# A change to a kernel

A Trainium2 kernel in raw Bass for eight cores. Each change is traced through the code before it is run; then its result is given, and at the end why.

## The inputs

From the reference program:

~~~python
kernel_name = 'mk_seq_preln_d1_jaxref_2048_1e8b78'
def setup_inputs(seed: int = 0):
    np.random.seed(seed)
    _w = jnp.asarray
    def _L0_attn_setup():
        import jax, jax.numpy as jnp
        import numpy as np
        B, S, D, H, DK, DL, DR = (2, 2048, 2048, 16, 128, 512, 64)
        EPS = 1e-06
        def _rmsnorm(x, w):
            return x * jax.lax.rsqrt(jnp.mean(x * x, axis=-1, keepdims=True) + EPS) * w
        def _rope_tables(seq_len, d):
            quarter = d // 4
            freq = (1.0 / 10000.0) ** jnp.linspace(0.0, 1.0, quarter, dtype=jnp.float32)
            freq = jnp.concatenate([freq, jnp.zeros((quarter,), jnp.float32)])
            theta = jnp.arange(seq_len, dtype=jnp.float32)[:, None] * freq[None, :]
            return (jnp.cos(theta), jnp.sin(theta))
        def _apply_rope(x, cos, sin):
            half = x.shape[-1] // 2
            x1, x2 = (x[..., :half], x[..., half:])
            c = cos[None, None, :, :]
            s = sin[None, None, :, :]
            y1 = x1 * c + x2 * s
            y2 = -x1 * s + x2 * c
            return jnp.concatenate([y1, y2], axis=-1)
        key = jax.random.key(seed)
        ks = jax.random.split(key, 9)
        w = lambda k, sh: jax.random.normal(k, sh, jnp.float32) * 0.02
        return {'x': jax.random.normal(ks[0], (B, S, D), jnp.float32), 'wq': w(ks[1], (D, H * DK)), 'w_kv_down': w(ks[2], (D, DL)), 'w_k_rope': w(ks[3], (DL, H * DR)), 'w_k_nope': w(ks[4], (DL, H * (DK - DR))), 'wv': w(ks[5], (DL, H * DK)), 'wo': w(ks[6], (H * DK, D)), 'q_norm_w': jnp.ones((DK,), jnp.float32), 'k_norm_w': jnp.ones((DK,), jnp.float32)}
    _L0_attn_in = _L0_attn_setup()
    def _L0_ffn_setup():
        import jax, jax.numpy as jnp
        import numpy as np
        D_MODEL = 2048
        D_FF = 8192
        BATCH = 4
        SEQ = 2048
        MAX_EXP = 4
        NUM_BITS = 8
        C_CHUNKS = 2
        SCALE = 0.1
        def _pow2_ternary(key, out_dim, in_dim, max_exp):
            k1, k2 = jax.random.split(key)
            t = jax.random.randint(k1, (out_dim, in_dim), -1, 2).astype(jnp.float32)
            e = jax.random.randint(k2, (out_dim, in_dim), 0, max_exp + 1).astype(jnp.float32)
            return t * jnp.exp2(-e)
        def _lookup_act(h):
            total_bits = NUM_BITS * C_CHUNKS
            qmax = 2 ** (total_bits - 1) - 1
            qmin = -2 ** (total_bits - 1)
            q = jnp.clip(jnp.round(h / SCALE), qmin, qmax)
            return jax.nn.gelu(q * SCALE)
        key = jax.random.key(seed)
        kx, k1, k2 = jax.random.split(key, 3)
        x = jax.random.normal(kx, (BATCH, SEQ, D_MODEL), dtype=jnp.float32)
        W1 = _pow2_ternary(k1, D_FF, D_MODEL, MAX_EXP)
        W2 = _pow2_ternary(k2, D_MODEL, D_FF, MAX_EXP)
        return {'x': x, 'W1': W1, 'W2': W2}
    _L0_ffn_in = _L0_ffn_setup()
    _d = {
        "L0_attn_x": _L0_attn_in["x"],
        "L0_attn_wq": _L0_attn_in["wq"],
        "L0_attn_w_kv_down": _L0_attn_in["w_kv_down"],
        "L0_attn_w_k_rope": _L0_attn_in["w_k_rope"],
        "L0_attn_w_k_nope": _L0_attn_in["w_k_nope"],
        "L0_attn_wv": _L0_attn_in["wv"],
        "L0_attn_wo": _L0_attn_in["wo"],
        "L0_attn_q_norm_w": _L0_attn_in["q_norm_w"],
        "L0_attn_k_norm_w": _L0_attn_in["k_norm_w"],
        "L0_ffn_W1": _L0_ffn_in["W1"],
        "L0_ffn_W2": _L0_ffn_in["W2"],
    }
    _x0 = _d["L0_attn_x"]
    _d["L0_attn_x"] = jax.random.normal(jax.random.fold_in(jax.random.key(seed), 1), (8, 2048, 2048), dtype=_x0.dtype)
    del _x0
    return _d
~~~

## The kernel

This version passes the check below. Parts that the changes do not touch are left out, as marked.

~~~python
import contextlib
import numpy as np
import concourse.bass as bass
import concourse.mybir as mybir
from concourse.alu_op_type import AluOpType as OP
from concourse.bass_utils import run_bass_kernel_spmd
F32 = mybir.dt.float32
BF16 = mybir.dt.bfloat16
AF = mybir.ActivationFunctionType
AX = mybir.AxisListType.X
S, D, H, DK, DL, DFF = 2048, 2048, 16, 128, 512, 8192
M32 = float(np.float32(1.5 * 2 ** 23))
M64 = float(1.5 * 2 ** 52)
PI_LO = float(np.nextafter(np.float32(np.pi), np.float32(0.0)))
INV_2PI = float(np.float32(1.0 / (2.0 * np.pi)))
C2PI_HI = 6.28125
C2PI_LO = float(2.0 * np.pi - 6.28125)
EXP_ROOM = 75.0
LAST = 639
PERM = list(range(0, 16)) + list(range(32, 48)) + list(range(16, 32)) + list(range(48, 128))
FREQ = [float(f) for f in
        np.float32(1.0 / 10000.0) ** np.linspace(0.0, 1.0, 16, dtype=np.float32)]
BASE = 16512
# ... lines 24 to 26 left out
MISC = R34 + 65536
def steps():
    out = []
    for g in range(4):
        for qb in range(4):
            for hh in range(4):
                for kt in range(4 * qb + 4):
                    out.append((g, qb, hh, kt))
    return out
STEPS = steps()
UNIT_END = [n for n, (g, qb, hh, kt) in enumerate(STEPS) if kt == 4 * qb + 3]
def unit_of(n):
    g, qb, hh, kt = STEPS[n]
    return g * 16 + qb * 4 + hh
def diag_of(n):
    g, qb, hh, kt = STEPS[n]
    return kt - 4 * qb
DIAG_UPTO = [sum(1 for m in range(n + 1) if diag_of(m) >= 0) for n in range(640)]
def kb_of(i):
    if i < 4:
        return -27 + 5 * i
    if i < 8:
        return -5 + 5 * (i - 4)
    if i < 16:
        return 15 + 8 * (i - 8)
    return 80 + 9 * (i - 16)
KB = {kb_of(i): i for i in range(64)}
K_SQ, K_V, K_RED, K_RS, K_NORM, K_TR = 1, 3, 4, 5, 8, 11
IT0 = -28
QKV0 = 57
TSEQ = sorted([(kb_of(i) + K_TR, 0, i) for i in range(64)] +
              [(UNIT_END[u] + 6, 1, u) for u in range(64)])
TIDX = {(kind, i): e for e, (it, kind, i) in enumerate(TSEQ)}
TAT = {}
for _e, (_it, _kind, _i) in enumerate(TSEQ):
    TAT.setdefault(_it, []).append((_kind, _i))
QSEQ = [(r // 4, 4 * tb + r % 4) for tb in range(4) for r in range(8)] + \
       [(g, tc) for g in (2, 3) for tc in range(16)]
QEND = [max(n for n in range(64) if QSEQ[n][0] == g) for g in range(4)]
LN_TR = {3: 4, 5: 5, 6: 6, 7: 7, 9: 8, 11: 9, 13: 10, 15: 11, 17: 12, 19: 13, 21: 14, 23: 15}
LN_PREP = {0: 4, 2: 5, 3: 6, 5: 7, 6: 8, 8: 9, 10: 10, 12: 11, 14: 12, 16: 13, 18: 14, 20: 15}
NPRE, NRING = 4, 12
def w_index(tb, part, k):
    return tb * 128 + part * 64 + k
def a_pos(fc):
    if fc < 16:
        return 32 + fc
    if fc < 48:
        return fc - 16
    return fc
def build_nc():
    nc = bass.Bass("TRN2", target_bir_lowering=False)
    def din(name, shape):
        return nc.dram_tensor(name, shape, F32, kind="ExternalInput").ap()
    x_h = din("x", [S, D])
    wkv_h = din("wkvp", [128, 16, 512])
# ... lines 83 to 88 left out
    qw_h = din("qw", [DK, 1])
    kw_h = din("kw", [DK, 1])
    qwr_h = din("qwr", [1, DK])
    kwr_h = din("kwr", [1, DK])
    out_h = nc.dram_tensor("out", [S, D], F32, kind="ExternalOutput").ap()
    w1b_h = nc.dram_tensor("w1b", [64, 128, 2048], BF16, kind="Internal").ap()
    w2b_h = nc.dram_tensor("w2b", [64, 128, 2048], BF16, kind="Internal").ap()
    x2_h = nc.dram_tensor("x2s", [S, D], F32, kind="Internal").ap()
    def sb(name, shape, dt, off):
        return nc.alloc_sbuf_tensor_at(name, [128] + shape, dt, offset=off).ap()
# ... lines 99 to 112 left out
    ln1T = sb("ln1T", [16, 16, 128], BF16, R1)
# ... lines 114 to 119 left out
    latT = sb("latT", [4, 2048], BF16, R34)
    wkv = sb("wkv", [16, 512], BF16, R34 + 16384)
    wk = sb("wk", [4, 2048], BF16, R34 + 16384)
    wq = [sb("wq0", [16, 512], BF16, R34 + 32768), sb("wq1", [16, 512], BF16, R34 + 49152)]
# ... lines 124 to 132 left out
    Z = MISC + 2560
# ... lines 134 to 136 left out
    qn = [sb(f"qn{i}", [4, 128], BF16, Z + 4096 + 1024 * i) for i in range(2)]
    avt = [sb(f"avt{i}", [4, 128], BF16, Z + 4096 + 1024 * i) for i in range(2)]
    rt1 = sb("rt1", [4, 2, 16], F32, Z + 6144)
    rt2 = sb("rt2", [4, 2, 16], F32, Z + 6656)
    ktoka = [sb(f"ktoka{i}", [4, 128], BF16, Z + 7168 + 1024 * i) for i in range(2)]
    ktokb = [sb(f"ktokb{i}", [4, 128], BF16, R34 + 49152 + 1024 * i) for i in range(4)]
    ktok = [ktoka[i % 2] if i < 5 else ktokb[i % 4] for i in range(64)]
    KFREE = [None if i < 2 or 5 <= i < 9 else i - 2 if i < 5 else i - 4 for i in range(64)]
    ksq = sb("ksq", [4, 128], F32, Z + 9216)
    t1 = [sb(f"t1{i}", [512], F32, Z + 2048 * i) for i in range(2)]
    t2 = [sb(f"t2{i}", [512], F32, Z + 4096 + 2048 * i) for i in range(2)]
    V0 = Z + 11264
    sqj = sb("sqj", [4, 128], BF16, V0 + 1056)
# ... lines 150 to 160 left out
    kwc = sb("kwc", [1], F32, V0 + 800)
    qwc = sb("qwc", [1], F32, V0 + 832)
# ... lines 163 to 168 left out
    qwb = sb("qwb", [128], F32, R2 + 12288)
    kwb = sb("kwb", [128], F32, R2 + 12800)
    qkm = sb("qkm", [2], F32, R2 + 13312)
    bnd = sb("bnd", [1], F32, R2 + 13344)
    def view(ap, off, dims):
        return bass.AP(ap.tensor, ap.offset + off, [[ap.ap[0][0], 128]] + dims)
    with contextlib.ExitStack() as stk:
        bank = [stk.enter_context(nc.psum_tensor(f"b{i}", [128, 512], F32))[:, :]
                for i in range(8)]
        bankh = [b.bitcast(BF16) for b in bank]
        def sem(name):
            return stk.enter_context(nc.semaphore(name))
        def sems(name, n):
            return [stk.enter_context(nc.semaphore(f"{name}{i}")) for i in range(n)]
        d_sm = sem("d_sm")
        d_xa = sems("d_xa", 3)
        d_kv = sem("d_kv")
        d_wq = sems("d_wq", 4)
# ... lines 187 to 207 left out
        s_ln = sem("s_ln")
        s_lT = sem("s_lT")
        s_lE = sem("s_lE")
        s_m2 = sem("s_m2")
        s_r2 = sem("s_r2")
        s_n2 = sem("s_n2")
        s_a2 = sem("s_a2")
# ... lines 215 to 217 left out
        s_latE = sem("s_latE")
        s_Q = sem("s_Q")
        s_qss = sem("s_qss")
        s_qsd = sem("s_qsd")
        s_qn = sem("s_qn")
        s_qro = sem("s_qro")
        s_qT = sem("s_qT")
        s_qE = sem("s_qE")
# ... lines 226 to 248 left out
        s_f2E = sem("s_f2E")
        def sync_prog(sy):
            sy.dma_start(out=xa[0], in_=x_h[0:128, :]).then_inc(d_xa[0], 16)
            sy.dma_start(out=qwc, in_=qw_h).then_inc(d_sm, 16)
            sy.dma_start(out=kwc, in_=kw_h).then_inc(d_sm, 16)
            sy.dma_start(out=qwb, in_=bass.AP(qwr_h.tensor, 0, [[0, 128], [1, 128]])
                         ).then_inc(d_sm, 16)
            sy.dma_start(out=kwb, in_=bass.AP(kwr_h.tensor, 0, [[0, 128], [1, 128]])
                         ).then_inc(d_sm, 16)
            for c in range(1, 16):
                if c >= 3:
                    sy.wait_ge(s_ln, c - 2)
                sy.dma_start(out=xa[c % 3], in_=x_h[c * 128:(c + 1) * 128, :]
                             ).then_inc(d_xa[c % 3], 16)
            sy.wait_ge(s_av, 480)
            for c in range(3):
                sy.dma_start(out=xd[c], in_=x_h[c * 128:(c + 1) * 128, :]).then_inc(d_xd[c], 16)
            sy.wait_ge(d_c[0], 128)
            sy.wait_ge(s_av, 640)
            for w in range(NPRE):
                sy.dma_start(out=wpre[w], in_=w1b_h[w]).then_inc(d_wp[w], 16)
            for c in range(16):
                sy.wait_ge(s_woE, 4 * c + 4)
                sy.dma_start(out=x2_h[c * 128:(c + 1) * 128, :], in_=xd[c % 3]
                             ).then_inc(d_xs[c % 3], 16)
                if c + 3 < 16:
                    sy.wait_ge(s_a2, c + 1)
                    sy.wait_ge(d_xs[c % 3], 16 * (c // 3 + 1))
                    sy.dma_start(out=xd[c % 3], in_=x_h[(c + 3) * 128:(c + 4) * 128, :]
                                 ).then_inc(d_xd[c % 3], 16)
            for c in range(3):
                sy.wait_ge(d_xs[c], 16 * len(range(c, 16, 3)))
            sy.wait_ge(s_wo, 64)
            for w in range(NPRE, 512):
                tb, part, k = w // 128, w % 128 // 64, w % 64
                r = w - NPRE
                if tb == 0 and k % 8 == 0:
                    sy.wait_ge(d_c[part * 8 + k // 8], 128)
                if r >= NRING:
                    sy.wait_ge(s_w, w - NRING + 1)
                if part == 1 and k % 16 == 4:
                    dq = k // 16
                    for tcl in range(4):
                        m = (tb * 4 + dq) * 4 + tcl
                        if m >= 8:
                            sy.wait_ge(d_o[m % 8], 16 * (m // 8))
                        row = (tb * 4 + tcl) * 128
                        sy.dma_start(out=xr[m % 8],
                                     in_=x2_h[row:row + 128, dq * 512:(dq + 1) * 512]
                                     ).then_inc(d_xr[m % 8], 16)
                src = (w1b_h if part == 0 else w2b_h)[k]
                sy.dma_start(out=wr[r % NRING], in_=src).then_inc(d_w[r % NRING], 16)
            for i in range(8):
                sy.wait_ge(d_o[i], 16 * 8)
        def gpsimd_prog(g):
            def load_cast(out, in_, sm):
                g.dma_start(out=out, in_=in_, max_dma_last_dim=8192).then_inc(sm, 16)
            def cast_batch(b):
                if b >= 3:
                    g.wait_ge(d_c[b - 3], 128)
                src, dst, k0 = (w1_h, w1b_h, 8 * b) if b < 8 else (w2_h, w2b_h, 8 * (b - 8))
                for k in range(k0, k0 + 8):
                    g.dma_start(out=dst[k], in_=src[k]).then_inc(d_c[b], 16)
            def load_halves(out, in_, sm):
                for p in range(2):
                    load_cast(out[:, 8 * p:8 * p + 8, :], in_[:, 8 * p:8 * p + 8, :], sm)
# ... lines 315 to 328 left out
                            base=0, channel_multiplier=1)
            g.affine_select(tri, tri, pattern=[[1, 128]], compare_op=OP.is_ge, fill=0.0,
                            base=0, channel_multiplier=-1).then_inc(s_cst, 1)
            load_halves(wkv, wkv_h, d_kv)
            g.wait_ge(d_sm, 64)
            g.memset(qwc[0:32, :], 1.0).then_inc(s_cst, 1)
            g.wait_ge(s_ln, 1)
            load_halves(wq[1], wq_h[1], d_wq[1])
            g.wait_ge(s_Q, 12)
            cast_batch(0)
            g.wait_ge(s_Q, 20)
            cast_batch(1)
            g.wait_ge(s_Q, QEND[0] + 1)
            load_halves(wq[0], wq_h[2], d_wq[2])
            g.wait_ge(s_lat, 16)
            load_cast(wk, wk_h, d_wk)
            g.wait_ge(s_Q, QEND[1] + 1)
            load_halves(wq[1], wq_h[3], d_wq[3])
            cast_batch(2)
            g.wait_ge(s_Q, 40)
            cast_batch(3)
            g.wait_ge(s_Q, QEND[2] + 1)
            load_cast(wv, wv_h, d_wv)
            cast_batch(4)
            g.wait_ge(s_Q, 57)
            g.memset(vt[0][:, :, :, 128:129], 1.0).then_inc(s_ones, 1)
            def key_part(it):
                if it - K_SQ in KB:
                    i = KB[it - K_SQ]
                    g.wait_ge(s_kc, i + 1)
                    if i >= 1:
                        g.wait_ge(s_kred, i)
                    g.tensor_tensor(ksq, ktok[i], ktok[i], OP.mult).then_inc(s_ksq, 1)
                if it - K_RS in KB:
                    i = KB[it - K_RS]
                    g.wait_ge(s_kred, i + 1)
                    g.tensor_scalar(kms, kss[i % 2], 128.0 * 1e-6, None, OP.add).then_inc(s_kms, 1)
                    g.wait_ge(s_kms, i + 1)
                    g.tensor_tensor(krs[i % 2], kms, half, OP.pow).then_inc(s_krs, 1)
            for it in range(IT0, 0):
                key_part(it)
            g.wait_ge(s_Q, 64)
            g.memset(vt[1][:, :, :, 128:129], 1.0).then_inc(s_ones, 1)
            for it in range(0, 643):
                key_part(it)
                if it % 48 == 20 and 5 + it // 48 < 16:
                    cast_batch(5 + it // 48)
                if it == 518:
                    g.wait_ge(s_T, TIDX[0, 63] + 1)
                    g.wait_ge(s_V, 64)
                    for q in range(4):
                        load_cast(wo[q], wo_h[q], d_wo[q])
        def rope(v, buf, ct, st, tc):
            xv = view(buf, 0, [[128, 4], [16, 2], [1, 16]])
            v.tensor_tensor(rt1, xv, ct, OP.mult)
            v.tensor_tensor(rt2, xv, st, OP.mult)
            v.drain()
            v.tensor_tensor(buf[:, :, 0:16], rt1[:, :, 0, :], rt2[:, :, 1, :], OP.add)
            return v.tensor_tensor(buf[:, :, 16:32], rt1[:, :, 1, :], rt2[:, :, 0, :], OP.subtract)
        def vector_prog(v):
# ... lines 389 to 407 left out
            def stats(c):
                v.wait_ge(d_xa[c % 3], 16 * (c // 3 + 1))
                for j in range(4):
                    v.bn_stats(bn[c % 2][:, j, :], xa[c % 3][:, 512 * j:512 * j + 512])
                v.drain()
                v.bn_aggr(mv[c % 2], bn[c % 2]).then_inc(s_st, 1)
            def factors(c):
                v.wait_ge(s_sd, c + 1)
                v.reciprocal(rr[c % 2], sd[c % 2])
                v.drain()
                v.scalar_tensor_tensor(nm[c % 2], mv[c % 2][:, 0:1], -1.0, rr[c % 2],
                                       OP.mult, OP.mult).then_inc(s_rn, 1)
            def ln_copy(c):
                for p in range(2):
                    v.wait_ge(s_lT, 2 * c + p + 1)
                    v.tensor_copy(view(ln1T, c * 2048 + p * 1024, [[1, 1024]]), bankh[6 + p]
                                  ).then_inc(s_lE, 1)
            stats(0)
            stats(1)
            factors(0)
# ... lines 428 to 459 left out
            def q_post(n):
                g, tc = QSEQ[n]
                v.wait_ge(s_qsd, n + 1)
                v.reciprocal(qr[n % 2], qsd[n % 2])
                v.drain()
                if n >= 2:
                    v.wait_ge(s_qT, n - 1)
                v.tensor_tensor(qn[n % 2], view(bank[n % 2], 0, [[128, 4], [1, 128]]),
                                view(qr[n % 2], 0, [[1, 4], [0, 128]]), OP.mult).then_inc(s_qn, 1)
                v.drain()
                rope(v, qn[n % 2], view(cq, tc * 32, [[0, 4], [16, 2], [1, 16]]),
                     view(sq, tc * 32, [[0, 4], [16, 2], [1, 16]]), tc).then_inc(s_qro, 1)
            def q_copy(n):
                g, tc = QSEQ[n]
                v.wait_ge(s_qT, n + 1)
                v.tensor_scalar(qT[:, 4 * g:4 * g + 4, tc * 128:(tc + 1) * 128],
                                view(bankh[2 + n % 2], 0, [[128, 4], [1, 128]]), qwc, None,
                                OP.mult).then_inc(s_qE, 1)
            def key_part(it):
                if it - K_RED in KB:
                    i = KB[it - K_RED]
                    g, kt = i // 16, i % 16
                    if g >= 2 and kt == 0:
                        v.wait_ge(s_av, 160 * (g - 1))
                    v.wait_ge(s_V, i + 1)
                    if i == 0:
                        v.wait_ge(s_Q, 57)
                    if i == 16:
                        v.wait_ge(s_Q, 64)
                    v.tensor_copy(vt[g % 2][:, kt, :, 0:128],
                                  view(bank[6], 0, [[128, 4], [1, 128]])).then_inc(s_vE, 1)
                    v.wait_ge(s_ksq, i + 1)
                    v.tensor_reduce(kss[i % 2], ksq, axis=AX, op=OP.add).then_inc(s_kred, 1)
                if it - K_NORM in KB:
                    i = KB[it - K_NORM]
                    v.wait_ge(s_krs, i + 1)
                    v.tensor_tensor(ktok[i], ktok[i],
                                    view(krs[i % 2], 0, [[1, 4], [0, 128]]), OP.mult)
                    v.drain()
                    tc = i % 16
                    rope(v, ktok[i], view(ck, tc * 16, [[0, 4], [0, 2], [1, 16]]),
                         view(sk, tc * 16, [[0, 4], [0, 2], [1, 16]]), tc).then_inc(s_kro, 1)
            def key_copy(i):
                g, kt = i // 16, i % 16
                v.wait_ge(s_T, TIDX[0, i] + 1)
                v.tensor_scalar(kT[g % 2][:, :, kt * 128:(kt + 1) * 128],
                                view(bankh[7], 0, [[128, 4], [1, 128]]), kwc, None,
                                OP.mult).then_inc(s_TE, 1)
            def out_copy(u):
                g, qb, hh = u // 16, u // 4 % 4, u % 4
                v.wait_ge(s_T, TIDX[1, u] + 1)
                v.tensor_copy(qT[:, 4 * g + hh, qb * 512:(qb + 1) * 512], bankh[7][:, 0:512]
                              ).then_inc(s_TE, 1)
            v.wait_ge(s_cst, 2)
            for n in range(64):
                if n in LN_PREP:
                    stats(LN_PREP[n])
                q_post(n)
                if n >= 1:
                    q_copy(n - 1)
                if n in LN_PREP:
                    factors(LN_PREP[n])
                if n in LN_TR:
                    ln_copy(LN_TR[n])
                if n >= QKV0:
                    for it in range(IT0 + 4 * (n - QKV0), IT0 + 4 * (n - QKV0) + 4):
                        key_part(it)
                        for kind, i in TAT.get(it, []):
                            key_copy(i)
            q_copy(63)
            def av_out(u):
                b = 2 + 2 * (u % 2)
                if u >= 2:
                    v.wait_ge(s_T, TIDX[1, u - 2] + 1)
                v.wait_ge(s_av, UNIT_END[u] + 1)
                for p in range(2):
                    v.reciprocal(rl[:, 2 * p:2 * p + 2], view(bank[b + p], 128, [[129, 2]]))
                v.drain()
                for p in range(2):
                    v.tensor_tensor(avt[u % 2][:, 2 * p:2 * p + 2, :],
                                    view(bank[b + p], 0, [[129, 2], [1, 128]]),
                                    view(rl, 2 * p, [[1, 2], [0, 128]]), OP.mult
                                    ).then_inc(s_avE, 1)
            for it in range(0, 644):
                if 1 <= it <= 640 and diag_of(it - 1) >= 0:
                    n = it - 1
                    c0 = 128 * diag_of(n)
                    v.wait_ge(s_exp, n + 1)
# ... lines 548 to 557 left out
            def factors2(c):
                v.wait_ge(s_r2, c + 1)
                v.reciprocal(rr[c % 2], sd[c % 2])
                v.drain()
                v.scalar_tensor_tensor(nm[c % 2], mv[c % 2][:, 0:1], -1.0, rr[c % 2],
                                       OP.mult, OP.mult).then_inc(s_n2, 1)
            def ln_copy2(c):
                for p in range(2):
                    v.wait_ge(s_T2, 2 * c + p + 1)
                    v.tensor_copy(qT[:, 8 * p:8 * p + 8, c * 128:(c + 1) * 128],
                                  view(bankh[6 + p], 0, [[128, 8], [1, 128]])).then_inc(s_E2, 1)
# ... lines 569 to 584 left out
            def f1_out(tb, fc):
                k = tb * 64 + fc
                v.wait_ge(s_w, w_index(tb, 0, fc) + 1)
                v.tensor_scalar(t1[k % 2], bank[4 * (tb % 2) + fc % 4], M32, -M32, OP.add, OP.add
                                ).then_inc(s_f1a, 1)
                v.drain()
                if k >= 2:
                    v.wait_ge(s_gel, k - 1)
                v.tensor_scalar(t2[k % 2], t1[k % 2], 32767.0, -32768.0, OP.min, OP.max
                                ).then_inc(s_f1b, 1)
# ... lines 595 to 608 left out
                        v.tensor_tensor(xr[m % 8], bank[b0 + tcl], xr[m % 8], OP.add
                                        ).then_inc(s_f2E, 1)
        def scalar_prog(s):
            s.wait_ge(s_ang, 1)
            s.activation(tb_s, tb_r, AF.Sin).then_inc(s_sin, 1)
            s.activation(tb_h, tb_r, AF.Sin, scale=0.5).then_inc(s_sin, 1)
            def root(c):
                s.wait_ge(s_st, c + 1)
                s.activation(sd[c % 2], mv[c % 2][:, 1:2], AF.Sqrt, bias=eps1).then_inc(s_sd, 1)
            def apply(c):
                s.wait_ge(s_rn, c + 1)
                if c >= 2:
                    s.wait_ge(s_lT, 2 * (c - 2) + 2)
                s.activation(lna[c % 2], xa[c % 3], AF.Identity, scale=rr[c % 2], bias=nm[c % 2]
                             ).then_inc(s_ln, 1)
            root(0)
            root(1)
            apply(0)
            s.wait_ge(s_bnd, 1)
            s.activation(nb, bnd, AF.Sqrt, scale=128.0).then_inc(s_bsq, 1)
            for c in range(1, 3):
                root(c + 1)
                apply(c)
            apply(3)
            def key_part(it):
                if it in KB:
                    i = KB[it]
                    s.wait_ge(s_K, i + 1)
                    if KFREE[i] is not None:
                        s.wait_ge(s_T, TIDX[0, KFREE[i]] + 1)
                    s.activation(view(ktok[i], 0, [[1, 512]]), bank[6], AF.Copy
                                 ).then_inc(s_kc, 1)
            for n in range(64):
                if n in LN_PREP:
                    root(LN_PREP[n])
                if n < 32 and n % 8 == 4:
                    tb = n // 8
                    for dl in range(4):
                        i = 4 * tb + dl
                        s.wait_ge(s_lat, i + 1)
                        s.activation(latT[:, dl, tb * 512:tb * 512 + 512], bank[4 + i % 2], AF.Copy
                                     ).then_inc(s_latE, 1)
                s.wait_ge(s_Q, n + 1)
                if n >= 2:
                    s.wait_ge(s_qn, n - 1)
                for hh in range(4):
                    a = s.activation(sqj[:, hh, :], bank[n % 2][:, hh * 128:(hh + 1) * 128], AF.Square,
                                     accum_out=qss[n % 2][:, hh:hh + 1])
                a.then_inc(s_qss, 1)
                s.wait_ge(s_qss, n + 1)
                s.activation(qsd[n % 2], qss[n % 2], AF.Sqrt, scale=1.0 / 128.0, bias=epsq
                             ).then_inc(s_qsd, 1)
                if n in LN_PREP:
                    apply(LN_PREP[n])
                if n >= QKV0:
                    for it in range(IT0 + 4 * (n - QKV0), IT0 + 4 * (n - QKV0) + 4):
                        key_part(it)
            s.wait_ge(s_nb, 1)
            for it in range(0, 643):
                if it <= LAST:
                    c0 = 128 * max(diag_of(it), 0)
                    s.wait_ge(s_S, it + 1)
# ... lines 671 to 694 left out
        def tensor_prog(t):
            def ln_t(c):
                t.wait_ge(s_ln, c + 1)
                for p in range(2):
                    if c >= 1:
                        t.wait_ge(s_lE, 2 * (c - 1) + p + 1)
                    for i in range(8):
                        dc = 8 * p + i
                        tr = t.transpose(bankh[6 + p][:, i * 128:(i + 1) * 128],
                                         lna[c % 2][:, dc * 128:(dc + 1) * 128], ident)
                    tr.then_inc(s_lT, 1)
            def latent(tb, dl):
                i = tb * 4 + dl
                if i >= 2:
                    t.wait_ge(s_latE, i - 1)
                for dc in range(16):
                    mm = t.matmul(bank[4 + i % 2], wkv[:, dc, dl * 128:(dl + 1) * 128],
                                  ln1T[:, 4 * tb:4 * tb + 4, dc, :],
                                  start=(dc == 0), stop=(dc == 15))
                mm.then_inc(s_lat, 1)
            def q_mm(n):
                g, tc = QSEQ[n]
                if tc == 0:
                    t.wait_ge(d_wq[g], 32)
                if g == 0:
                    t.wait_ge(s_lE, 2 * tc + 2)
                if n >= 2:
                    t.wait_ge(s_qn, n - 1)
                for dc in range(16):
                    mm = t.matmul(bank[n % 2], ln1T[:, tc, dc, :], wq[g % 2][:, dc, :],
                                  start=(dc == 0), stop=(dc == 15))
                mm.then_inc(s_Q, 1)
            def q_t(n):
                t.wait_ge(s_qro, n + 1)
                if n >= 2:
                    t.wait_ge(s_qE, n - 1)
                for hh in range(4):
                    tr = t.transpose(bankh[2 + n % 2][:, hh * 128:(hh + 1) * 128],
                                     qn[n % 2][:, hh, :], ident)
                tr.then_inc(s_qT, 1)
            def key_part(it):
                if it in KB:
                    i = KB[it]
                    if i == 0:
                        t.wait_ge(d_wk, 16)
                        t.wait_ge(s_latE, 16)
                        t.wait_ge(s_lE, 32)
                    else:
                        t.wait_ge(s_vE, i)
                    g, kt = i // 16, i % 16
                    for dl in range(4):
                        mm = t.matmul(bank[6], latT[:, dl, kt * 128:(kt + 1) * 128],
                                      wk[:, dl, g * 512:(g + 1) * 512],
                                      start=(dl == 0), stop=(dl == 3))
                    mm.then_inc(s_K, 1)
                if it - K_V in KB:
                    i = KB[it - K_V]
                    if i == 0:
                        t.wait_ge(d_wv, 16)
                    t.wait_ge(s_kc, i + 1)
                    g, kt = i // 16, i % 16
                    for dl in range(4):
                        mm = t.matmul(bank[6], latT[:, dl, kt * 128:(kt + 1) * 128],
                                      wv[:, dl, g * 512:(g + 1) * 512],
                                      start=(dl == 0), stop=(dl == 3))
                    mm.then_inc(s_V, 1)
            def key_t(i):
                e = TIDX[0, i]
                if e >= 1:
                    t.wait_ge(s_TE, e)
                t.wait_ge(s_kro, i + 1)
                for hh in range(4):
                    tr = t.transpose(bankh[7][:, hh * 128:(hh + 1) * 128], ktok[i][:, hh, :],
                                     ident)
                tr.then_inc(s_T, 1)
            def out_t(u):
                t.wait_ge(s_TE, TIDX[1, u])
                t.wait_ge(s_avE, 2 * u + 2)
                for qc in range(4):
                    tr = t.transpose(bankh[7][:, qc * 128:(qc + 1) * 128], avt[u % 2][:, qc, :],
                                     ident)
                tr.then_inc(s_T, 1)
            t.wait_ge(s_cst, 1)
            for c in range(4):
                ln_t(c)
            for n in range(64):
                q_mm(n)
                if n in LN_TR:
                    ln_t(LN_TR[n])
                if n >= 1:
                    q_t(n - 1)
                if n < 32 and n % 8 == 3:
                    if n == 3:
                        t.wait_ge(d_kv, 32)
                    for dl in range(4):
                        latent(n // 8, dl)
                if n >= QKV0:
                    for it in range(IT0 + 4 * (n - QKV0), IT0 + 4 * (n - QKV0) + 4):
                        key_part(it)
                        for kind, i in TAT.get(it, []):
                            key_t(i)
            q_t(63)
            t.wait_ge(s_qE, 64)
            t.wait_ge(s_ones, 2)
            def score(n):
                g, qb, hh, kt = STEPS[n]
                c0 = 128 * max(diag_of(n), 0)
                if hh == 0 and kt >= 4 * qb:
                    t.wait_ge(s_TE, TIDX[0, 16 * g + kt] + 1)
                if n >= 2:
                    t.wait_ge(s_exp, n - 1)
                t.matmul(bank[n % 2][:, c0:512], kT[g % 2][:, hh, kt * 128:(kt + 1) * 128],
                         qT[:, 4 * g + hh, qb * 512 + c0:(qb + 1) * 512],
                         start=True, stop=True).then_inc(s_S, 1)
            def weigh(n):
                g, qb, hh, kt = STEPS[n]
                u, j = unit_of(n), diag_of(n)
                b = 2 + 2 * (u % 2)
                if kt == 0 and u >= 2:
                    t.wait_ge(s_avE, 2 * (u - 2) + 2)
                if hh == 0 and kt >= 4 * qb:
                    t.wait_ge(s_vE, 16 * g + kt + 1)
                if j >= 0:
                    t.wait_ge(s_msk, DIAG_UPTO[n])
                else:
                    t.wait_ge(s_exp, n + 1)
                for qc in range(max(j, 0), 4):
                    mm = t.matmul(bank[b + qc // 2][:, (qc % 2) * 129:(qc % 2) * 129 + 129],
                                  pt[n % 4][:, qc * 128:(qc + 1) * 128], vt[g % 2][:, kt, hh, :],
                                  start=(kt == 0 and qc % 2 == 0), stop=(j == qc and qc % 2 == 1))
                mm.then_inc(s_av, 1)
            for it in range(0, 644):
                if it <= LAST:
                    score(it)
                key_part(it)
                for kind, i in TAT.get(it, []):
                    if kind == 0:
                        key_t(i)
# ... lines 833 to 869 left out
            def wait_weight(w):
                if w < NPRE:
                    t.wait_ge(d_wp[w], 16)
                    return wpre[w]
                r = w - NPRE
                t.wait_ge(d_w[r % NRING], 16 * (r // NRING + 1))
                return wr[r % NRING]
# ... lines 877 to 892 left out
            def f2_bank_free(tb, dq, tcl):
                if dq == 0:
                    if tb == 0:
                        t.wait_ge(s_E2, 32)
                    else:
                        t.wait_ge(s_f2E, ((tb - 1) * 4 + 3) * 4 + tcl + 1)
                elif dq == 1:
                    t.wait_ge(s_f1a, tb * 64 + 61 + tcl)
                else:
                    t.wait_ge(s_f2E, (tb * 4 + dq - 2) * 4 + tcl + 1)
# ... lines 903 to 906 left out
                def one(fs, tcl):
                    fc = fq * 4 + fs
                    if fc == 0:
                        f2_bank_free(tb, dq, tcl)
                    if dq == 0 and tcl == 0:
                        t.wait_ge(s_gel, tb * 64 + fc + 1)
                    col = a_pos(fc)
                    return t.matmul(bank[b0 + tcl], act[:, col, tcl * 128:(tcl + 1) * 128],
                                    wt[:, fs * 512:(fs + 1) * 512],
                                    start=(fc == 0), stop=(fc == 63))
# ... lines 917 to 942 left out
_NC_CACHE = None
def kernel(L0_attn_x, L0_attn_wq, L0_attn_w_kv_down, L0_attn_w_k_rope,
# ... lines 945 to 949 left out
    wq = np.asarray(L0_attn_wq, dtype=f32).reshape(D, H, DK)[:, :, PERM].reshape(D, H * DK)
    wkv = np.asarray(L0_attn_w_kv_down, dtype=f32)
# ... lines 952 to 971 left out
    if _NC_CACHE is None:
        _NC_CACHE = build_nc()
# ... lines 974 to 978 left out
~~~

## The check

Each version is built for the chip and then run in the instruction-level simulator with its race detector on. The run must end, and the outputs must be finite and agree with the reference within bounds. A version can fail by a data race, a semaphore race, a deadlock, NaN or inf, wrong values, a read of memory that it has not written, or a refusal by the build. The simulator fills memory that was never written with NaN and refuses most reads of bytes that still belong to an earlier tile.

## Change 1, to the kernel above

~~~diff
--- before.py
+++ after.py
@@ -43,18 +43,25 @@
     return kt - 4 * qb
 DIAG_UPTO = [sum(1 for m in range(n + 1) if diag_of(m) >= 0) for n in range(640)]
 def kb_of(i):
-    if i < 4:
-        return -27 + 5 * i
+    if i < 6:
+        return (-26, -22, -18, -14, -6, -2)[i]
     if i < 8:
-        return -5 + 5 * (i - 4)
+        return 4 + 5 * (i - 6)
     if i < 16:
         return 15 + 8 * (i - 8)
     return 80 + 9 * (i - 16)
 KB = {kb_of(i): i for i in range(64)}
-K_SQ, K_V, K_RED, K_RS, K_NORM, K_TR = 1, 3, 4, 5, 8, 11
+K_SQ, K_V, K_RED, K_RS = 1, 2, 3, 4
+def k_norm(i):
+    return kb_of(i) + (6 if i < 6 else 8)
+def k_tr(i):
+    return kb_of(i) + (8 if i < 6 else 11)
+NORM_AT = {k_norm(i): i for i in range(64)}
 IT0 = -28
 QKV0 = 57
-TSEQ = sorted([(kb_of(i) + K_TR, 0, i) for i in range(64)] +
+def its_of(n):
+    return range(IT0 + 4 * (n - QKV0), IT0 + 4 * (n - QKV0) + 4)
+TSEQ = sorted([(k_tr(i), 0, i) for i in range(64)] +
               [(UNIT_END[u] + 6, 1, u) for u in range(64)])
 TIDX = {(kind, i): e for e, (it, kind, i) in enumerate(TSEQ)}
 TAT = {}
@@ -63,6 +70,14 @@
 QSEQ = [(r // 4, 4 * tb + r % 4) for tb in range(4) for r in range(8)] + \
        [(g, tc) for g in (2, 3) for tc in range(16)]
 QEND = [max(n for n in range(64) if QSEQ[n][0] == g) for g in range(4)]
+TILES = []
+for _n in range(64):
+    TILES.append(("q", _n))
+    if _n < 32 and _n % 8 == 3:
+        TILES += [("l", _n // 8 * 4 + _d) for _d in range(4)]
+TPOS = {x: m for m, x in enumerate(TILES)}
+QBANK = [(0, 1, 4, 5)[TPOS["q", n] % 4] for n in range(64)]
+LBANK = [(0, 1, 4, 5)[TPOS["l", i] % 4] for i in range(16)]
 LN_TR = {3: 4, 5: 5, 6: 6, 7: 7, 9: 8, 11: 9, 13: 10, 15: 11, 17: 12, 19: 13, 21: 14, 23: 15}
 LN_PREP = {0: 4, 2: 5, 3: 6, 5: 7, 6: 8, 8: 9, 10: 10, 12: 11, 14: 12, 16: 13, 18: 14, 20: 15}
 NPRE, NRING = 4, 12
@@ -140,8 +155,8 @@
     rt2 = sb("rt2", [4, 2, 16], F32, Z + 6656)
     ktoka = [sb(f"ktoka{i}", [4, 128], BF16, Z + 7168 + 1024 * i) for i in range(2)]
     ktokb = [sb(f"ktokb{i}", [4, 128], BF16, R34 + 49152 + 1024 * i) for i in range(4)]
-    ktok = [ktoka[i % 2] if i < 5 else ktokb[i % 4] for i in range(64)]
-    KFREE = [None if i < 2 or 5 <= i < 9 else i - 2 if i < 5 else i - 4 for i in range(64)]
+    ktok = [ktoka[i % 2] if i < 6 else ktokb[i % 4] for i in range(64)]
+    KFREE = [None if i < 2 or 6 <= i < 10 else i - 2 if i < 6 else i - 4 for i in range(64)]
     ksq = sb("ksq", [4, 128], F32, Z + 9216)
     t1 = [sb(f"t1{i}", [512], F32, Z + 2048 * i) for i in range(2)]
     t2 = [sb(f"t2{i}", [512], F32, Z + 4096 + 2048 * i) for i in range(2)]
@@ -208,6 +223,7 @@
         s_ln = sem("s_ln")
         s_lT = sem("s_lT")
         s_lE = sem("s_lE")
+        s_lF = sem("s_lF")
         s_m2 = sem("s_m2")
         s_r2 = sem("s_r2")
         s_n2 = sem("s_n2")
@@ -249,12 +265,6 @@
         s_f2E = sem("s_f2E")
         def sync_prog(sy):
             sy.dma_start(out=xa[0], in_=x_h[0:128, :]).then_inc(d_xa[0], 16)
-            sy.dma_start(out=qwc, in_=qw_h).then_inc(d_sm, 16)
-            sy.dma_start(out=kwc, in_=kw_h).then_inc(d_sm, 16)
-            sy.dma_start(out=qwb, in_=bass.AP(qwr_h.tensor, 0, [[0, 128], [1, 128]])
-                         ).then_inc(d_sm, 16)
-            sy.dma_start(out=kwb, in_=bass.AP(kwr_h.tensor, 0, [[0, 128], [1, 128]])
-                         ).then_inc(d_sm, 16)
             for c in range(1, 16):
                 if c >= 3:
                     sy.wait_ge(s_ln, c - 2)
@@ -329,27 +339,32 @@
                             base=0, channel_multiplier=1)
             g.affine_select(tri, tri, pattern=[[1, 128]], compare_op=OP.is_ge, fill=0.0,
                             base=0, channel_multiplier=-1).then_inc(s_cst, 1)
-            load_halves(wkv, wkv_h, d_kv)
             g.wait_ge(d_sm, 64)
             g.memset(qwc[0:32, :], 1.0).then_inc(s_cst, 1)
-            g.wait_ge(s_ln, 1)
+            g.wait_ge(d_wq[0], 32)
+            load_halves(wkv, wkv_h, d_kv)
+            g.wait_ge(d_kv, 32)
             load_halves(wq[1], wq_h[1], d_wq[1])
-            g.wait_ge(s_Q, 12)
+            g.wait_ge(s_Q, 8)
             cast_batch(0)
+            g.wait_ge(s_Q, 14)
+            cast_batch(1)
             g.wait_ge(s_Q, 20)
-            cast_batch(1)
+            cast_batch(2)
             g.wait_ge(s_Q, QEND[0] + 1)
             load_halves(wq[0], wq_h[2], d_wq[2])
             g.wait_ge(s_lat, 16)
             load_cast(wk, wk_h, d_wk)
             g.wait_ge(s_Q, QEND[1] + 1)
             load_halves(wq[1], wq_h[3], d_wq[3])
-            cast_batch(2)
-            g.wait_ge(s_Q, 40)
+            g.wait_ge(s_Q, 34)
             cast_batch(3)
+            g.wait_ge(s_Q, 41)
+            cast_batch(4)
             g.wait_ge(s_Q, QEND[2] + 1)
             load_cast(wv, wv_h, d_wv)
-            cast_batch(4)
+            g.wait_ge(s_Q, 51)
+            cast_batch(5)
             g.wait_ge(s_Q, 57)
             g.memset(vt[0][:, :, :, 128:129], 1.0).then_inc(s_ones, 1)
             def key_part(it):
@@ -371,8 +386,8 @@
             g.memset(vt[1][:, :, :, 128:129], 1.0).then_inc(s_ones, 1)
             for it in range(0, 643):
                 key_part(it)
-                if it % 48 == 20 and 5 + it // 48 < 16:
-                    cast_batch(5 + it // 48)
+                if it % 46 == 20 and 6 + it // 46 < 16:
+                    cast_batch(6 + it // 46)
                 if it == 518:
                     g.wait_ge(s_T, TIDX[0, 63] + 1)
                     g.wait_ge(s_V, 64)
@@ -418,10 +433,8 @@
                 v.scalar_tensor_tensor(nm[c % 2], mv[c % 2][:, 0:1], -1.0, rr[c % 2],
                                        OP.mult, OP.mult).then_inc(s_rn, 1)
             def ln_copy(c):
-                for p in range(2):
-                    v.wait_ge(s_lT, 2 * c + p + 1)
-                    v.tensor_copy(view(ln1T, c * 2048 + p * 1024, [[1, 1024]]), bankh[6 + p]
-                                  ).then_inc(s_lE, 1)
+                v.wait_ge(s_lT, 2 * c + 1)
+                v.tensor_copy(view(ln1T, c * 2048, [[1, 1024]]), bankh[6]).then_inc(s_lE, 1)
             stats(0)
             stats(1)
             factors(0)
@@ -464,7 +477,7 @@
                 v.drain()
                 if n >= 2:
                     v.wait_ge(s_qT, n - 1)
-                v.tensor_tensor(qn[n % 2], view(bank[n % 2], 0, [[128, 4], [1, 128]]),
+                v.tensor_tensor(qn[n % 2], view(bank[QBANK[n]], 0, [[128, 4], [1, 128]]),
                                 view(qr[n % 2], 0, [[1, 4], [0, 128]]), OP.mult).then_inc(s_qn, 1)
                 v.drain()
                 rope(v, qn[n % 2], view(cq, tc * 32, [[0, 4], [16, 2], [1, 16]]),
@@ -490,8 +503,8 @@
                                   view(bank[6], 0, [[128, 4], [1, 128]])).then_inc(s_vE, 1)
                     v.wait_ge(s_ksq, i + 1)
                     v.tensor_reduce(kss[i % 2], ksq, axis=AX, op=OP.add).then_inc(s_kred, 1)
-                if it - K_NORM in KB:
-                    i = KB[it - K_NORM]
+                if it in NORM_AT:
+                    i = NORM_AT[it]
                     v.wait_ge(s_krs, i + 1)
                     v.tensor_tensor(ktok[i], ktok[i],
                                     view(krs[i % 2], 0, [[1, 4], [0, 128]]), OP.mult)
@@ -510,27 +523,32 @@
                 v.wait_ge(s_T, TIDX[1, u] + 1)
                 v.tensor_copy(qT[:, 4 * g + hh, qb * 512:(qb + 1) * 512], bankh[7][:, 0:512]
                               ).then_inc(s_TE, 1)
+            def key_steps(its):
+                for it in its:
+                    key_part(it)
+                    for kind, i in TAT.get(it, []):
+                        key_copy(i)
             v.wait_ge(s_cst, 2)
             for n in range(64):
                 if n in LN_PREP:
                     stats(LN_PREP[n])
+                if n >= QKV0:
+                    key_steps(its_of(n)[0:2])
                 q_post(n)
-                if n >= 1:
-                    q_copy(n - 1)
+                if n >= 2:
+                    q_copy(n - 2)
                 if n in LN_PREP:
                     factors(LN_PREP[n])
                 if n in LN_TR:
                     ln_copy(LN_TR[n])
                 if n >= QKV0:
-                    for it in range(IT0 + 4 * (n - QKV0), IT0 + 4 * (n - QKV0) + 4):
-                        key_part(it)
-                        for kind, i in TAT.get(it, []):
-                            key_copy(i)
-            q_copy(63)
+                    key_steps(its_of(n)[2:4])
             def av_out(u):
                 b = 2 + 2 * (u % 2)
                 if u >= 2:
                     v.wait_ge(s_T, TIDX[1, u - 2] + 1)
+                else:
+                    v.wait_ge(s_qT, 64)
                 v.wait_ge(s_av, UNIT_END[u] + 1)
                 for p in range(2):
                     v.reciprocal(rl[:, 2 * p:2 * p + 2], view(bank[b + p], 128, [[129, 2]]))
@@ -541,6 +559,8 @@
                                     view(rl, 2 * p, [[1, 2], [0, 128]]), OP.mult
                                     ).then_inc(s_avE, 1)
             for it in range(0, 644):
+                if it < 2:
+                    q_copy(62 + it)
                 if 1 <= it <= 640 and diag_of(it - 1) >= 0:
                     n = it - 1
                     c0 = 128 * diag_of(n)
@@ -609,6 +629,12 @@
                         v.tensor_tensor(xr[m % 8], bank[b0 + tcl], xr[m % 8], OP.add
                                         ).then_inc(s_f2E, 1)
         def scalar_prog(s):
+            s.dma_start(out=qwc, in_=qw_h).then_inc(d_sm, 16)
+            s.dma_start(out=kwc, in_=kw_h).then_inc(d_sm, 16)
+            s.dma_start(out=qwb, in_=bass.AP(qwr_h.tensor, 0, [[0, 128], [1, 128]])
+                        ).then_inc(d_sm, 16)
+            s.dma_start(out=kwb, in_=bass.AP(kwr_h.tensor, 0, [[0, 128], [1, 128]])
+                        ).then_inc(d_sm, 16)
             s.wait_ge(s_ang, 1)
             s.activation(tb_s, tb_r, AF.Sin).then_inc(s_sin, 1)
             s.activation(tb_h, tb_r, AF.Sin, scale=0.5).then_inc(s_sin, 1)
@@ -621,15 +647,24 @@
                     s.wait_ge(s_lT, 2 * (c - 2) + 2)
                 s.activation(lna[c % 2], xa[c % 3], AF.Identity, scale=rr[c % 2], bias=nm[c % 2]
                              ).then_inc(s_ln, 1)
+            def ln_copy(c):
+                s.wait_ge(s_lT, 2 * c + 2)
+                s.activation(view(ln1T, c * 2048 + 1024, [[1, 1024]]), bankh[7], AF.Copy
+                             ).then_inc(s_lF, 1)
             root(0)
             root(1)
             apply(0)
             s.wait_ge(s_bnd, 1)
             s.activation(nb, bnd, AF.Sqrt, scale=128.0).then_inc(s_bsq, 1)
-            for c in range(1, 3):
-                root(c + 1)
-                apply(c)
+            root(2)
+            apply(1)
+            ln_copy(0)
+            root(3)
+            apply(2)
+            ln_copy(1)
             apply(3)
+            ln_copy(2)
+            ln_copy(3)
             def key_part(it):
                 if it in KB:
                     i = KB[it]
@@ -646,13 +681,16 @@
                     for dl in range(4):
                         i = 4 * tb + dl
                         s.wait_ge(s_lat, i + 1)
-                        s.activation(latT[:, dl, tb * 512:tb * 512 + 512], bank[4 + i % 2], AF.Copy
+                        s.activation(latT[:, dl, tb * 512:tb * 512 + 512], bank[LBANK[i]], AF.Copy
                                      ).then_inc(s_latE, 1)
+                if n >= QKV0:
+                    key_part(its_of(n)[0])
+                    key_part(its_of(n)[1])
                 s.wait_ge(s_Q, n + 1)
                 if n >= 2:
                     s.wait_ge(s_qn, n - 1)
                 for hh in range(4):
-                    a = s.activation(sqj[:, hh, :], bank[n % 2][:, hh * 128:(hh + 1) * 128], AF.Square,
+                    a = s.activation(sqj[:, hh, :], bank[QBANK[n]][:, hh * 128:(hh + 1) * 128], AF.Square,
                                      accum_out=qss[n % 2][:, hh:hh + 1])
                 a.then_inc(s_qss, 1)
                 s.wait_ge(s_qss, n + 1)
@@ -660,10 +698,13 @@
                              ).then_inc(s_qsd, 1)
                 if n in LN_PREP:
                     apply(LN_PREP[n])
+                if n in LN_TR:
+                    ln_copy(LN_TR[n])
                 if n >= QKV0:
-                    for it in range(IT0 + 4 * (n - QKV0), IT0 + 4 * (n - QKV0) + 4):
-                        key_part(it)
+                    key_part(its_of(n)[2])
+                    key_part(its_of(n)[3])
             s.wait_ge(s_nb, 1)
+            s.wait_ge(s_qro, 64)
             for it in range(0, 643):
                 if it <= LAST:
                     c0 = 128 * max(diag_of(it), 0)
@@ -697,33 +738,40 @@
                 t.wait_ge(s_ln, c + 1)
                 for p in range(2):
                     if c >= 1:
-                        t.wait_ge(s_lE, 2 * (c - 1) + p + 1)
+                        t.wait_ge(s_lE if p == 0 else s_lF, c)
                     for i in range(8):
                         dc = 8 * p + i
                         tr = t.transpose(bankh[6 + p][:, i * 128:(i + 1) * 128],
                                          lna[c % 2][:, dc * 128:(dc + 1) * 128], ident)
                     tr.then_inc(s_lT, 1)
+            def bank_free(m):
+                if m >= 4:
+                    kind, k = TILES[m - 4]
+                    if kind == "q":
+                        t.wait_ge(s_qn, k + 1)
+                    else:
+                        t.wait_ge(s_latE, k + 1)
             def latent(tb, dl):
                 i = tb * 4 + dl
-                if i >= 2:
-                    t.wait_ge(s_latE, i - 1)
+                bank_free(TPOS["l", i])
                 for dc in range(16):
-                    mm = t.matmul(bank[4 + i % 2], wkv[:, dc, dl * 128:(dl + 1) * 128],
+                    mm = t.matmul(bank[LBANK[i]], wkv[:, dc, dl * 128:(dl + 1) * 128],
                                   ln1T[:, 4 * tb:4 * tb + 4, dc, :],
                                   start=(dc == 0), stop=(dc == 15))
                 mm.then_inc(s_lat, 1)
-            def q_mm(n):
+            def q_mm(n, part=range(16)):
                 g, tc = QSEQ[n]
                 if tc == 0:
                     t.wait_ge(d_wq[g], 32)
                 if g == 0:
-                    t.wait_ge(s_lE, 2 * tc + 2)
-                if n >= 2:
-                    t.wait_ge(s_qn, n - 1)
-                for dc in range(16):
-                    mm = t.matmul(bank[n % 2], ln1T[:, tc, dc, :], wq[g % 2][:, dc, :],
+                    t.wait_ge(s_lE, tc + 1)
+                    t.wait_ge(s_lF, tc + 1)
+                bank_free(TPOS["q", n])
+                for dc in part:
+                    mm = t.matmul(bank[QBANK[n]], ln1T[:, tc, dc, :], wq[g % 2][:, dc, :],
                                   start=(dc == 0), stop=(dc == 15))
-                mm.then_inc(s_Q, 1)
+                if part[-1] == 15:
+                    mm.then_inc(s_Q, 1)
             def q_t(n):
                 t.wait_ge(s_qro, n + 1)
                 if n >= 2:
@@ -738,7 +786,8 @@
                     if i == 0:
                         t.wait_ge(d_wk, 16)
                         t.wait_ge(s_latE, 16)
-                        t.wait_ge(s_lE, 32)
+                        t.wait_ge(s_lE, 16)
+                        t.wait_ge(s_lF, 16)
                     else:
                         t.wait_ge(s_vE, i)
                     g, kt = i // 16, i % 16
@@ -774,27 +823,32 @@
                     tr = t.transpose(bankh[7][:, qc * 128:(qc + 1) * 128], avt[u % 2][:, qc, :],
                                      ident)
                 tr.then_inc(s_T, 1)
+            def key_steps(its):
+                for it in its:
+                    key_part(it)
+                    for kind, i in TAT.get(it, []):
+                        key_t(i)
             t.wait_ge(s_cst, 1)
             for c in range(4):
                 ln_t(c)
             for n in range(64):
-                q_mm(n)
+                if n < QKV0:
+                    q_mm(n)
+                else:
+                    q_mm(n, range(0, 8))
+                    key_steps(its_of(n)[0:2])
+                    q_mm(n, range(8, 16))
                 if n in LN_TR:
                     ln_t(LN_TR[n])
-                if n >= 1:
-                    q_t(n - 1)
+                if n >= 2:
+                    q_t(n - 2)
                 if n < 32 and n % 8 == 3:
                     if n == 3:
                         t.wait_ge(d_kv, 32)
                     for dl in range(4):
                         latent(n // 8, dl)
                 if n >= QKV0:
-                    for it in range(IT0 + 4 * (n - QKV0), IT0 + 4 * (n - QKV0) + 4):
-                        key_part(it)
-                        for kind, i in TAT.get(it, []):
-                            key_t(i)
-            q_t(63)
-            t.wait_ge(s_qE, 64)
+                    key_steps(its_of(n)[2:4])
             t.wait_ge(s_ones, 2)
             def score(n):
                 g, qb, hh, kt = STEPS[n]
@@ -803,6 +857,10 @@
                     t.wait_ge(s_TE, TIDX[0, 16 * g + kt] + 1)
                 if n >= 2:
                     t.wait_ge(s_exp, n - 1)
+                else:
+                    t.wait_ge(s_qn, 61 + n)
+                if n == 480:
+                    t.wait_ge(s_qE, 64)
                 t.matmul(bank[n % 2][:, c0:512], kT[g % 2][:, hh, kt * 128:(kt + 1) * 128],
                          qT[:, 4 * g + hh, qb * 512 + c0:(qb + 1) * 512],
                          start=True, stop=True).then_inc(s_S, 1)
@@ -812,6 +870,8 @@
                 b = 2 + 2 * (u % 2)
                 if kt == 0 and u >= 2:
                     t.wait_ge(s_avE, 2 * (u - 2) + 2)
+                elif kt == 0:
+                    t.wait_ge(s_qE, 64)
                 if hh == 0 and kt >= 4 * qb:
                     t.wait_ge(s_vE, 16 * g + kt + 1)
                 if j >= 0:
@@ -826,6 +886,8 @@
             for it in range(0, 644):
                 if it <= LAST:
                     score(it)
+                if it < 2:
+                    q_t(62 + it)
                 key_part(it)
                 for kind, i in TAT.get(it, []):
                     if kind == 0:
~~~

### Trace

1. Diff in order:
 - `kb_of`, `K_*`, `k_norm`, `k_tr`, `NORM_AT`: key-step timing.
 - `its_of`, `TSEQ`, `TILES`, `QBANK`, `LBANK`: projection tiles rotate over banks 0, 1, 4, 5.
 - `ktok`, `KFREE`: keys 0-5 use `ktoka`, keys 6 and up use `ktokb`.
 - New `s_lF`; four small loads move from `sync_prog` to `scalar_prog`.
 - `gpsimd_prog`: load order, gates and cast batches.
 - Vector: `ln_copy` takes bank 6 only; key steps split around `q_post`; `q_copy` lags by two; `av_out` gains a wait.
 - Scalar: `ln_copy` takes bank 7; bank names; wait on `s_qro`.
 - Tensor: `bank_free`, split `q_mm`, later `q_t`, new waits in `score` and `weigh`, and `t.wait_ge(s_qE, 64)` removed from the front of the loop.

2. Bank rotation. q0..q3 sit at positions 0..3, l0..l3 at 4..7, q4 at 8. Latents come in fours, so q n uses `(0,1,4,5)[n%4]` and latent i uses `(0,1,4,5)[i%4]`. `bank_free(m)` waits on the tile four back, the last owner of that bank. l0 waits `s_qn` 1, q4 waits `s_latE` 1, q5 waits 2, q63 waits `s_qn` 60. Does `s_qn` also cover ScalarE's Square read? `q_post` waits `s_qsd`, which follows `s.wait_ge(s_qss, n + 1)`, so the squares have finished. Reuse is ordered.

3. Could latents deadlock at n=3? Tensor order is q_mm(3), ln_t(4), q_t(1), latents. l3 needs `s_qn` 4, from vector q_post(3), which needs scalar's roots of q3. None needs a latent. Scalar n=3 then runs apply(6) and ln_copy(4). apply(6) needs vector factors(6), which follows q_copy(1), which needs q_t(1); that is issued before the latents. Scalar n=4 copies latents before waiting on `s_Q` 5. No cycle.

4. Layer-norm split. Each of `s_lE` and `s_lF` now counts one per tile. `t.wait_ge(s_lE if p == 0 else s_lF, c)` demands copies 0..c-1 of the same bank. q_mm with g=0 waits both at `tc + 1`; key 0 waits both at 16. The halves written into `ln1T` are disjoint (offset 0 and 1024 of each 2048). A ScalarE Copy from PSUM as bf16 into SBUF is a legal read: the Trainium skill's PSUM page allows any dtype read at element alignment.

5. Prologue order on ScalarE: apply(1), ln_copy(0), root(3), apply(2), ln_copy(1), apply(3), ln_copy(2), ln_copy(3). ln_copy(0) needs ln_t(0), hence apply(0) only. ln_copy(1) needs `s_lT` 4, which apply(3) already required as `2 * (c - 2) + 2` = 4. ln_copy(2) and (3) need vector copies 1 and 2, which precede vector's main loop, since `LN_TR` starts at tile 4. Vector lines 428-459 are left out; their placement is constrained by those same waits. root(c) still follows apply(c-2), so `nm` and `rr` are not overwritten early. Later, n=5: apply(7) needs ln_t(5), which waits `s_lF` 5 from scalar n=3. Closed.

6. Key schedule. Starts: -26, -22, -18, -14, -6, -2, 4, 9, 15, 23, ..., 71, 80. Transposes: -18, -14, -10, -6, 2, 6, 15, 20, 26. Norms: -20, -16, -12, -8, 0, 4, 12, 17, 23: no duplicates, so `NORM_AT` loses none. For key 0: K at -26, square -25, V -24, reduce -23, Pool root -22, norm -20, transpose -18. K of key 1 at -22 waits `s_vE` 1, given at -23.

7. Key 2 at -18 reuses key 0's `ktoka[0]` and waits for its transpose, also at -18. Does this cycle? Tensor issues K(2), then key_t(0), and needs `s_kc` 3 only at -16. Scalar waits for key_t(0), then copies. No cycle. Keys 4 and 5 wait on -10 and -6. Keys 6-9 take `ktokb` 2, 3, 0, 1; key 10 waits on key 6. `ktokb` overlies `wq[1]`, last read by q63; scalar has passed `s_Q` 64 before it=4.

8. `kss` and `krs` slots: reduce(i+2) waits `s_ksq` i+3, and Pool issues that square after root(i). root(i+2) waits `s_kred` i+3, after vector norm(i) (+6 against +11). At the changeover norm(5)=4 and reduce(7)=12, norm(6)=12 and reduce(8)=18. Order holds.

9. Interleaving for n=57..63: tensor issues half of q_mm, two key steps, the other half, q_t(n-2), two key steps. Vector puts the first pair before q_post(n), and scalar before `s_Q` n+1, so neither requires the unfinished q tile. The q group's partial sum stays in bank 0, 1, 4 or 5; keys use 6 and 7, so `first_mm` clearing (zero region is a bank × quadrants, per the Trainium skill's PSUM page) cannot touch it. `s_Q` is raised only when `part[-1] == 15`.

10. kT[0] is written from -18, at n=59 rather than n=60. Is its memory still `ln1T` in use? The placement of kT is left out; the printed gate for group 0 is `s_Q` 57, and vector passes `v.wait_ge(s_Q, 57)` at -23, then q_post(59) implies `s_Q` 60. No printed line demands more.

11. q lag. q_post(n) waits `s_qT` n-1, from q_t(n-2), issued after q_mm(n). q_t(n-2) waits `s_qro` n-1 and `s_qE` n-3; vector q_copy(n-4) ran at n-2. Tail: tensor q_t(62), q_t(63) at it=0, 1; vector q_copy(62), (63) at the same trips, before masks. q_t(63) wants `s_qE` 62, given at n=63.

12. What did the removed `s_qE` 64 wait protect?
 - Banks 0 and 1: score(0) and score(1) wait `s_qn` 61 and 62, for q60 and q61.
 - Banks 2-5: weigh for u=0, 1 waits `s_qE` 64 at kt=0, covering q transposes and q62, q63.
 - `qT`: q_t(61) had waited `s_qE` 60, covering groups 0-2 (n up to 47); score 480, the first of group 3, waits 64.
 - `qn` shared with `avt`: `v.wait_ge(s_qT, 64)`.
 - Scalar scratch and rope tables: `s.wait_ge(s_qro, 64)`.
 Part of `weigh`'s caller is left out, but q_t(63) precedes it=1's later work.

13. Score deadlines: kt=4 at n=20, kt=7 at n=23 against transpose 20, kt=15 at n=111 against 82. Met.

14. Pool. Waiting `d_wq[0]` 32 relies on its load in left-out lines before it; q_mm(0) requires the same count. wkv, then wq[1], depend on DMAs only. Dropping `s_ln` 1 concerns wq[1]; printed scratch (`qwb`, `qkm`) is in R2, not R34. wk over wkv still waits `s_lat` 16. Batches 0-5 come before the loop, 6..15 at 20, 66, ..., 434: each once, and b waits b-3.

15. The moved loads share `d_sm`, but the wait is 64, the sum of all four, so completion order does not matter. ScalarE may issue HWDGE copies.

16. Forecast: no fault found. The riskiest access is the early score and weigh into former projection banks, closed by `t.wait_ge(s_qn, 61 + n)` and `t.wait_ge(s_qE, 64)`. Residual doubt lies in left-out placements (kT, tables, wq[0] load). A pass is expected.

Verdict before the run: it passes the check (chance of passing: 82 in 100).

### Result

The version passed the check. It also gave the right result on a Trainium2 chip.

## Why change 1 passed

A near version deadlocked:

~~~text
DeadlockException: Deadlock detected!
simulate(): machine quiescent with 5 timeline(s) still parked — deadlock:
  Core 0: ACT waits for PE, PE waits for ACT.
  Core 0: ACT is stuck at I-7688 (EventSemaphore, just before kernel.py:669): s_T (Sem208) is 0 and must be >= 1. PE I-11927 (Matmult, kernel.py:811) would add 1, but comes 9 instructions after I-11918, where PE is stuck; 127 more instructions would add to it.
  Core 0: PE is stuck at I-11918 (EventSemaphore, just before kernel.py:801): s_kc (Sem201) is 2 and must be >= 3. ACT I-7689 (Activation, kernel.py:669) would add 1, but comes 1 instruction after I-7688, where ACT is stuck; 61 more instructions would add to it.
[cut]
~~~

From that version to this one:

~~~diff
--- before.py
+++ after.py
@@ -52,10 +52,15 @@
     return 80 + 9 * (i - 16)
 KB = {kb_of(i): i for i in range(64)}
-K_SQ, K_V, K_RED, K_RS, K_NORM, K_TR = 1, 2, 3, 4, 8, 11
+K_SQ, K_V, K_RED, K_RS = 1, 2, 3, 4
+def k_norm(i):
+    return kb_of(i) + (6 if i < 6 else 8)
+def k_tr(i):
+    return kb_of(i) + (8 if i < 6 else 11)
+NORM_AT = {k_norm(i): i for i in range(64)}
 IT0 = -28
 QKV0 = 57
 def its_of(n):
     return range(IT0 + 4 * (n - QKV0), IT0 + 4 * (n - QKV0) + 4)
-TSEQ = sorted([(kb_of(i) + K_TR, 0, i) for i in range(64)] +
+TSEQ = sorted([(k_tr(i), 0, i) for i in range(64)] +
               [(UNIT_END[u] + 6, 1, u) for u in range(64)])
 TIDX = {(kind, i): e for e, (it, kind, i) in enumerate(TSEQ)}
@@ -499,6 +504,6 @@
                     v.wait_ge(s_ksq, i + 1)
                     v.tensor_reduce(kss[i % 2], ksq, axis=AX, op=OP.add).then_inc(s_kred, 1)
-                if it - K_NORM in KB:
-                    i = KB[it - K_NORM]
+                if it in NORM_AT:
+                    i = NORM_AT[it]
                     v.wait_ge(s_krs, i + 1)
                     v.tensor_tensor(ktok[i], ktok[i],
~~~

The riskiest place is the reuse of the two `ktoka` slots by keys 2 to 5, now that keys start at -26, -22, -18, -14. ScalarE must not copy key 2 over key 0 until key 0 is transposed (`KFREE[2]` is 0, so it waits `s_T` 1). TensorE must therefore issue `key_t(0)` before it waits for key 2's copy. `k_tr` adds 8 to the key's start for `i < 6`: `key_t(0)` comes at -18, and key 2's V matmuls, behind `t.wait_ge(s_kc, i + 1)`, come at -18 + 2 = -16.

The near version had `K_TR` 11 for all keys, so `key_t(0)` came at -15, after V(2) at -16. The message shows this cycle: ACT waits for `s_T` to be 1 and sees 0; PE waits for `s_kc` 3 with 2, and the Matmult that would raise `s_T` comes 9 instructions later. Key 1 had the same fault: -11 against V(3) at -12 (not reached in that run).

The deciding rule comes from the code, and the message agrees: each engine's program runs in order, so a wait cannot be met by an increment that stands behind it in a cycle. `k_norm` at 6 puts the norm at -20, before that transpose.

The trace in hindsight. Step 7 decided it: `key_t(0)` stands at -18 and "needs `s_kc` 3 only at -16", the order that the near version broke. Recounted, steps 6 and 8 also hold (norm -20, transpose -18, root(2) after norm(0)). Steps 5, 10 and 14 lean on left-out lines: the vector prologue, where `kT` lies, and the first `wq[0]` load; step 12 on part of `weigh`'s caller. The pass settles these doubts for the simulator, and the right result on the chip shows no harm there.

To carry over. When key starts are drawn closer together while buffers stay two deep, compare for each key the slot at which the old occupant is transposed with the slot at which the same in-order engine first waits for the new occupant: the transpose must be issued first.
